# A change to a kernel

A Trainium2 kernel in raw Bass. Each change is traced through the code before it is run; then its result is given, and at the end why.

## The inputs

From the reference program:

~~~python
kernel_name = 'mk_adaln_attn_ffn_d1_seqx_r4_aaa5e3'
~~~

The reference program's inputs, by name, type and shape:

~~~text
x: float32 [64, 64, 256]
cond_64: float32 [64, 64]
fside_16xSxS_0: float32 [16, 64, 64]
mask_BxS_bk0: bool [64, 64]
L0_cond_wt: float32 [8, 256]
L0_cond_wg: float32 [8, 64]
L0_cond_w_gate: float32 [8, 256, 128]
L0_cond_w_up: float32 [8, 256, 128]
L0_cond_w_down: float32 [8, 128, 256]
L0_cond_sw_gate: float32 [256, 256]
L0_cond_sw_up: float32 [256, 256]
L0_cond_sw_down: float32 [256, 256]
L0_attn_Wq: float32 [256, 256]
L0_attn_Wk: float32 [256, 256]
L0_attn_Wv: float32 [256, 256]
L0_attn_Wo: float32 [256, 256]
L0_attn_rel_emb: float32 [32, 16]
L0_cond2_g_in: float32 [256]
L0_cond2_null_attn_bias: float32 [16]
L0_cond2_Wq: float32 [256, 1024]
L0_cond2_Wkv: float32 [256, 128]
L0_cond2_Wo: float32 [1024, 256]
L0_cond2_g_out: float32 [256]
L0_ffn_router_w: float32 [64, 256]
L0_ffn_correction_bias: float32 [64]
L0_ffn_up_w: float32 [64, 256, 128]
L0_ffn_down_w: float32 [64, 128, 256]
L0_ffn_shared_up_w: float32 [256, 512]
L0_ffn_shared_down_w: float32 [512, 256]
~~~

## The kernel

This version passes the check below. Parts that the changes do not touch are left out, as marked.

~~~python
import math
from collections import namedtuple
from contextlib import ExitStack
import numpy as np
import concourse.bass as bass
from concourse import mybir
F32 = mybir.dt.float32
F32R = mybir.dt.float32r
U8 = mybir.dt.uint8
ALU = mybir.AluOpType
ACT = mybir.ActivationFunctionType
AX = mybir.AxisListType
P = 128
SEQS, S, D = 64, 64, 256
T = SEQS * S
NT = T // P
BT = 512
NB = T // BT
TPB = BT // P
SPB = BT // S
C = D // P
# ... lines 22 to 27 left out
H2, DH2 = 16, 64
J2 = H2 // 2
KN = S + 1
# ... lines 31 to 65 left out
    def done(self, ins):
        self.k += 1
        ins.then_inc(self.sem, 1)
        self.eng.wait_ge(self.sem, self.base + self.k)
    def close(self):
        assert self.k == self.per, (self.k, self.per)
def wait(eng, sem, value):
    if not (isinstance(value, int) and value <= 0):
        eng.wait_ge(sem, value)
# ... lines 75 to 83 left out
def build(nc, x, xT, condT, cond, bias2, mask, w1gate, w1up, w1down, wtT, wgT,
# ... lines 85 to 87 left out
    with ctx:
# ... lines 89 to 97 left out
        ps = ctx.enter_context(nc.psum_tensor("ps", [P, 8, 512], F32))
# ... lines 99 to 102 left out
        ident = sb("ident", [P, P])
# ... lines 104 to 106 left out
        wq, wk, wv, wo = (wide[:, A1_FREE + i * C * D:A1_FREE + (i + 1) * C * D].rearrange("p (c n) -> p c n", c=C)
# ... lines 108 to 122 left out
        def make_identity(pool, seen, done):
            pool.memset(ident[:], 0.0).then_inc(seen, 1)
            pool.wait_ge(seen, 1)
            pool.affine_select(out=ident[:], in_=ident[:], compare_op=ALU.not_equal, fill=1.0, base=0,
# ... lines 127 to 141 left out
        def router1():
            ph = ExitStack()
            with ph:
# ... lines 145 to 162 left out
                def _(sp):
# ... lines 164 to 172 left out
                    for dst, src in ((wq, wqT), (wk, wkT), (wv, wvT), (wo, woT)):
                        sp.dma_start(dst, src.rearrange("(c p) n -> p c n", p=P)).then_inc(a1_in, 16)
                    sp.wait_ge(rel_sb, len(runs))
                    sp.dma_start(rel_rows.rearrange("q h r -> h q r"),
                                 reld.unsqueeze(1).to_broadcast([H1, S, REL])).then_inc(rel_out, 16)
# ... lines 178 to 194 left out
                def _(pe):
# ... lines 196 to 198 left out
                    def body(b):
# ... lines 200 to 202 left out
                        pe.matmul(ps[:, 0, :], wg[:],
                                  cT[:, bass.ds(b * SPB, SPB)].unsqueeze(2).to_broadcast([P, SPB, S]),
# ... lines 205 to 207 left out
                        for t in range(TPB):
                            last = pe.transpose(ps[:, 1, t * P:(t + 1) * P], lT[:, t * P:(t + 1) * P], ident[:])
# ... lines 210 to 212 left out
                def _(act):
                    def body(b):
# ... lines 215 to 217 left out
                        act.copy(xh[:, :, bass.ds(b * BT, BT)], feat[:, :, bass.ds(b * BT, BT)]).then_inc(xh_ready, 1)
                    turns(act, NB, body)
                    act.wait_ge(w_in[0], 48)
                    act.copy(wh[:, 0, :], wf[:, 0, :]).then_inc(wh_ready, 1)
# ... lines 222 to 224 left out
                def _(dve):
                    dve.wait_ge(rel_in, 16)
                    for lo, hi, bucket in runs:
                        dve.tensor_copy(reld[:, lo:hi], rel[:, bucket:bucket + 1].to_broadcast([H1, hi - lo])
# ... lines 229 to 240 left out
                    dve.tensor_tensor(s1[:], s1[:], stat[:].unsqueeze(2).to_broadcast([P, NT, E1]),
# ... lines 242 to 245 left out
                    st.done(dve.tensor_tensor(s1[:], s1[:], stat[:].unsqueeze(2).to_broadcast([P, NT, E1]), ALU.mult))
# ... lines 247 to 258 left out
                    dve.tensor_tensor(comb1[:, :, 0:E1], s1[:], stat[:].unsqueeze(2).to_broadcast([P, NT, E1]),
                                      ALU.mult)
                    dve.memset(comb1[:, :, E1:N1], 1.0)
        def experts():
# ... lines 263 to 265 left out
            with ph:
# ... lines 267 to 288 left out
                def _(sp):
                    def body(i):
# ... lines 291 to 293 left out
                        for g in range(NBLK // 8 // (TURNS - 1)):
                            sp.dma_start(slots8[bass.ds(i * (NBLK // 8 // (TURNS - 1)) + g, 1)]
                                         .rearrange("o p b d -> p (o b) d"),
                                         pad_row.unsqueeze(1).to_broadcast([P, 8, ROW])).then_inc(padded, 16)
# ... lines 298 to 336 left out
                def _(act):
                    def weights(pair, w):
                        act.wait_ge(w_in[w], (pair + 1) * 48)
                        wait(act, y_ps, (pair * 2 + w - 1) * NB)
                        act.copy(wh[:, w, :], wf[:, w, :]).then_inc(wh_ready, 1)
                    def body(turn, final):
                        for n in range(PER):
# ... lines 344 to 349 left out
                            act.copy(hh[:, n % 2, :], h[:, n % 2, :]).then_inc(hh_ready, 1)
# ... lines 351 to 399 left out
        def attention1(ph, flat, later):
# ... lines 401 to 404 left out
            PAIRS, RG = H1 // 2, 4
# ... lines 406 to 419 left out
            pT = flat[:, 4096:6144].rearrange("p (w j q) -> p w j q", w=2, j=PAIRS)
# ... lines 421 to 423 left out
            oT = part(2 * C * P).rearrange("p (w c q) -> p w c q", w=2, c=C)
            bst = sb("bst", [P, 6])
# ... lines 426 to 430 left out
            pT_ps, pT_sb, o_ps, oT_sb, yo_ps, added, stats, tile_done = (
                sem(n) for n in ("pT_ps", "pT_sb", "o_ps", "oT_sb", "yo_ps", "added", "stats", "tile_done"))
# ... lines 433 to 454 left out
            def gpsimd_program(pool):
# ... lines 456 to 469 left out
                def keys_apart(b, c):
# ... lines 471 to 473 left out
                    pool.tensor_tensor(kpd[:, b % 2, c], kk.unsqueeze(2).to_broadcast([P, SPB, 2, S]),
                                       own2[:].unsqueeze(1).unsqueeze(3).to_broadcast([P, SPB, 2, S]),
                                       ALU.mult).then_inc(kpd_ready, 1)
                def shift(n):
                    q = sc[:, n % TPB]
                    pool.wait_ge(s_max, n + 1)
                    pool.tensor_tensor(q, q, mx[:, n % TPB].unsqueeze(2).to_broadcast([P, H1, S]),
                                       ALU.subtract).then_inc(s_sh, 1)
                def normalize(n):
                    q = sc[:, n % TPB]
                    pool.wait_ge(r_ready, n + 1)
                    pool.tensor_tensor(q, q, rs[:, n % TPB].unsqueeze(2).to_broadcast([P, H1, S]),
# ... lines 486 to 501 left out
            def tensor_program(pe):
                def item(k):
# ... lines 504 to 507 left out
                    elif i < 2:
                        for t in range(TPB):
                            last = pe.transpose(ps[:, 1, t * P:(t + 1) * P],
                                                acc[:, b * TPB + t, i * P:(i + 1) * P], ident[:])
# ... lines 512 to 538 left out
                def transpose_p(n):
                    pe.wait_ge(p_ready, n + 1)
                    wait(pe, pT_sb, n)
                    for j in range(PAIRS):
                        last = pe.transpose(ps[:, 6 + j // 4, (j % 4) * P:(j % 4 + 1) * P],
                                            sc[:, n % TPB, 2 * j:2 * j + 2, :].rearrange("p h k -> p (h k)"),
                                            ident[:])
                    last.then_inc(pT_ps, 1)
                def outputs(n):
                    b, t = n // TPB, n % TPB
                    pe.wait_ge(pT_sb, n + 1)
# ... lines 550 to 552 left out
                    for c in range(C):
                        for s in range(2):
                            for jj in range(4):
                                j = 4 * c + jj
                                last = pe.matmul(ps[32 * jj:32 * (jj + 1), 0, c * P + s * S:c * P + (s + 1) * S],
                                                 vbd[:, b % 2, t, j, s].rearrange("p h d -> p (h d)"),
                                                 pT[:, n % 2, j, s * S:(s + 1) * S], start=True, stop=True)
                    last.then_inc(o_ps, 1)
                def project(n):
                    pe.wait_ge(oT_sb, n + 1)
                    for c in range(C):
                        last = pe.matmul(ps[:, 0, D:2 * D], oT[:, n % 2, c, :], wo[:, c, :],
# ... lines 565 to 593 left out
            def scalar_program(act):
                def item(k):
# ... lines 596 to 604 left out
                    if i == 0:
                        act.copy(hT[:, 0, :], ps[:, 1, :]).then_inc(item_out, 1)
                    elif i < 4:
                        wait(act, kpd_ready, (b - 1) * C + i - 1)
                        act.copy(kT[:, i - 2, :], ps[:, 1, :]).then_inc(item_out, 1)
# ... lines 610 to 613 left out
                    else:
# ... lines 615 to 617 left out
                        for dst, src in value_parts(b, 0):
                            last = act.copy(dst, src)
# ... lines 620 to 623 left out
                def transposed_p(n):
                    act.wait_ge(pT_ps, n + 1)
                    wait(act, o_ps, n - 1)
                    act.copy(pT[:, n % 2].rearrange("p j q -> p (j q)"), ps[:, 6:8, :].rearrange("p a b -> p (a b)")
                             ).then_inc(pT_sb, 1)
                def output(n):
                    act.wait_ge(o_ps, n + 1)
                    wait(act, yo_ps, n - 1)
                    act.copy(oT[:, n % 2].rearrange("p c q -> p (c q)"), ps[:, 0, 0:C * P]).then_inc(oT_sb, 1)
# ... lines 633 to 651 left out
            def vector_program(dve):
# ... lines 653 to 684 left out
                def projected(n):
# ... lines 686 to 691 left out
                    dve.bn_stats(bst[:], acc[:, n, :]).then_inc(stats, 1)
                    dve.wait_ge(stats, n + 1)
                    dve.bn_aggr(mv1[:, n, :], bst[:]).then_inc(tile_done, 1)
# ... lines 695 to 724 left out
        def attention2(ph, flat):
# ... lines 726 to 734 left out
            wq = piece(C * H2 * DH2).rearrange("p (c n) -> p c n", c=C)
            wkv = sb("wkv", [P, C, 2 * DH2])
            wkk = sb("wkk", [P, C, 2, DH2])
            wo = piece(J2 * D).rearrange("p (j n) -> p j n", j=J2)
            gin = sb("gin", [P, C])
            bias = piece(2 * J2 * KN).rearrange("p (h j k) -> p h j k", h=2, j=J2)
            mask8 = sb("mask8", [P, NT, S], U8)
            madd = piece(NT * KN).rearrange("p (t k) -> p t k", t=NT)
            bm = piece(4 * J2 * KN).rearrange("p (w h j k) -> p w h j k", w=2, h=2, j=J2)
            xb = piece(TPB * D).rearrange("p (t d) -> p t d", t=TPB)
            xT_ = piece(C * BT).rearrange("p (c t) -> p c t", c=C)
            q = piece(J2 * BT).rearrange("p (j t) -> p j t", j=J2)
            k = piece(SPB * KN).rearrange("p (s k) -> p s k", s=SPB)
            v = sb("v", [P, SPB, DH2])
# ... lines 749 to 762 left out
            sc = over([2, 2, 4, KN], False)
            mx = sb("mx", [P, 2, 8])
            rs = sb("rs", [P, 2, 8])
            pT = flat[:, 4096:5120].rearrange("p (a j q) -> p a j q", a=2, j=4)
            pn = flat[:, 5120:6144].rearrange("p (a j h k) -> p a j h k", a=2, j=4, h=2)
            vnull, vminus = sb("vnull", [P, 1]), sb("vminus", [1, DH2])
            oT = over([J2, P])
            bst = sb("bst", [P, 6])
# ... lines 771 to 774 left out
            causal, madd_ready, kk_ready, null_ready, vnull_in = (
                sem(n) for n in ("causal", "madd_ready", "kk_ready", "null_ready", "vnull_in"))
# ... lines 777 to 780 left out
            pT_ps, pT_sb, o_ps, oT_sb, yo_ps, tile_done, dve_step = (
                sem(n) for n in ("pT_ps", "pT_sb", "o_ps", "oT_sb", "yo_ps", "tile_done", "dve_step"))
# ... lines 783 to 785 left out
            before = sb("before", [P, P])
            ones = sb("ones", [P, P])
# ... lines 788 to 832 left out
            att = part(TPB * D).rearrange("p (t d) -> p t d", t=TPB)
# ... lines 834 to 837 left out
            stage = part(TPB * K2 * ROW).rearrange("p (t k r) -> p t k r", t=TPB, k=K2)
            route_in, made, init, eps_added, rooted, zc_ready, z_ready = (
                sem(n) for n in ("route_in", "made", "init", "eps_added", "rooted", "zc_ready", "z_ready"))
            score_ready, sel_ready, rank_read = sem("score_ready"), sem("sel_ready"), sem("rank_read")
            relu_ready, h_ready, sy_done, z_staged, w_staged, tables, tables_out, route_step = (
                sem(n) for n in ("relu_ready", "h_ready", "sy_done", "z_staged", "w_staged",
                                 "tables", "tables_out", "route_step"))
            sent = [sem(f"sent{t}") for t in range(TPB)]
            FILLS = 5
            HB = 2 * TPB
            M = NB * HB
            END = M + 19
            def pieces(b, i):
                r, nxt = b - 1, b + 1
                return (
                    (("Q", b, 1, 2), ("KV", b, 1)),
                    (("Q", b, 1, 3), ("X", nxt, 0), ("D", b - 2, 0)),
                    (("Q", nxt, 0, 0),),
                    (("Z", r, 0), ("Z", r, 1), ("Q", nxt, 0, 1), ("D", b - 2, 1)),
                    (("L", r), ("U", r, 0)),
                    (("U", r, 1), ("Q", nxt, 0, 2), ("Q", nxt, 0, 3), ("KV", nxt, 0)),
                    (("U", r, 2), ("X", nxt, 1), ("U", r, 3)),
                    (("R", r), ("Q", nxt, 1, 0), ("Q", nxt, 1, 1)))[i]
            def present(piece):
                return (1 if piece[0] in ("Q", "KV", "X") else 0) <= piece[1] < NB
            place = {}
            for m in range(END):
                for piece in pieces(m // HB, m % HB):
                    if present(piece):
                        place[piece] = len(place) % 2, len(place) // 2 + 1
            def routed(m):
                return [(r, m - HB * (r + 1)) for r in (m // HB - 1, m // HB - 2, m // HB - 3) if 0 <= r < NB]
            def load(sp):
                sp.dma_start(gin[:], g_in).then_inc(small_in, 16)
                sp.dma_start(wkv[:], wkv2.rearrange("(c p) n -> p c n", p=P)).then_inc(wkv_in, 16)
                for h in range(2):
                    sp.dma_start(bias[0:S, h, :, 0:S],
# ... lines 875 to 881 stand in the diff
                    sp.dma_start(k[h * DH2:(h + 1) * DH2, :, S:KN],
                                 cond[0, :].rearrange("(d o) -> d o", o=1).unsqueeze(1)
                                 .to_broadcast([DH2, SPB, 1])).then_inc(null_ready, 16)
                for h in range(2):
                    sp.dma_start(vnull[h * DH2:(h + 1) * DH2], cond[1, :].rearrange("(d o) -> d o", o=1)
                                 ).then_inc(vnull_in, 16)
                sp.dma_start(vminus[:], cond[1:2, :]).then_inc(vnull_in, 16)
                sp.dma_start(wq, wq2.rearrange("(c p) n -> p c n", p=P)).then_inc(w_in, 16)
                sp.dma_start(wo, wo2.rearrange("(j p) n -> p j n", p=P)).then_inc(wo_in, 16)
                sp.dma_start(goutb[:], g_row.to_broadcast([P, D])).then_inc(route_in, 16)
                sp.dma_start(cb[:], cbias.rearrange("(o e) -> o e", o=1).to_broadcast([P, E2])).then_inc(route_in, 16)
                sp.dma_start(rw[:], rwT.rearrange("(c p) e -> p c e", p=P)).then_inc(route_in, 16)
                for s in range(2):
                    sp.dma_start(mask8[s * S:(s + 1) * S],
                                 mask.rearrange("(t s) k -> s t k", s=2)[s:s + 1]
                                 .to_broadcast([S, NT, S])).then_inc(mask_in, 16)
            def sync_program(sp):
                sp.dma_start(w_su, up2s).then_inc(route_in, 16)
                sp.dma_start(w_sd, down2s).then_inc(route_in, 16)
                sp.wait_ge(tile_done, NT)
                sp.dma_start(w_up, up2).then_inc(w_res, 16)
                sp.wait_ge(z_staged, NT)
                sp.wait_ge(w_staged, NT)
                for bank in range(2):
                    sp.wait_ge(freed[bank], max(count for at_, count in place.values() if at_ == bank))
                sp.dma_start(w_dn[:, 0:EARLY], down2[:, 0:EARLY]).then_inc(wd_in, 16)
                sp.wait_ge(tables, 1)
                sp.dma_start(block_expert.rearrange("(c p) -> p c", p=P).unsqueeze(2), be_i[:].unsqueeze(2)
                             ).then_inc(tables_out, 16)
                sp.wait_ge(tables_out, 16)
            def pool_constants(pool):
                pool.memset(before[:], 1.0).then_inc(made, 1)
                pool.wait_ge(made, 1)
                pool.affine_select(out=before[:], in_=before[:], compare_op=ALU.is_gt, fill=0.0, base=0,
                                   pattern=[[1, P]], channel_multiplier=-1).then_inc(made, 1)
                pool.memset(ones[:], 1.0).then_inc(made, 1)
                pool.iota(ids_i[:], pattern=[[-P * K2, NT], [-1, K2]], base=T * K2, channel_multiplier=-K2
                          ).then_inc(made, 1)
                pool.iota(blk_i[:], pattern=[[P, 3]], base=0, channel_multiplier=1).then_inc(made, 1)
            def causal_bias(pool):
                pool.wait_ge(bias_in, 32)
                for h in range(2):
                    pool.affine_select(out=bias[0:S, h, :, 0:S], in_=bias[0:S, h, :, 0:S], compare_op=ALU.is_ge,
                                       fill=MASKED, base=0, pattern=[[0, J2], [-1, S]], channel_multiplier=1
                                       ).then_inc(causal, 1)
            def gpsimd_program(pool):
                pool.wait_ge(causal, 3)
                pool.wait_ge(bias2_in, 64)
                pool.wait_ge(madd_ready, 1)
                def bias_mask(n):
                    wait(pool, s_add, 2 * (n - 1))
                    pool.tensor_tensor(bm[:, n % 2].rearrange("p h j k -> p (h j) k"),
                                       bias.rearrange("p h j k -> p (h j) k"),
                                       madd[:, n:n + 1, :].to_broadcast([P, H2, KN]),
                                       ALU.add).then_inc(bm_ready, 1)
                def normalize(m):
                    pool.wait_ge(r_ready, m + 1)
                    wait(pool, pT_ps, m - 1)
                    pool.tensor_tensor(pn[:, m % 2].rearrange("p j h k -> p h j k"), sc[:, m % 2, :, :, 0:S],
                                       rs[:, m % 2].rearrange("p (h j) -> p h j", h=2).unsqueeze(3).to_broadcast([P, 2, 4, S]),
# ... lines 942 to 946 left out
                        pool.wait_ge(z_staged, r * TPB + t + 1)
                    for k_ in range(K2 // 2 * (i % 2), K2 // 2 * (i % 2 + 1)):
                        pool.indirect_dma_start(
                            out=x_slots, out_offset=bass.IndirectOffsetOnAxis(ap=sidx[:, t, k_:k_ + 1], axis=0),
                            in_=stage[:, t, k_, :], in_offset=None).then_inc(sent[t], 16)
                bias_mask(0)
                normalize(0)
                bias_mask(1)
                for m in range(END):
                    if m + 1 < M:
                        normalize(m + 1)
                    if m % 2 == 1 and (m + 3) // 2 < NT:
                        bias_mask((m + 3) // 2)
                    for r, age in routed(m):
                        if 11 <= age < 11 + HB:
                            send(r, age - 11)
                for t in range(TPB):
                    pool.wait_ge(sent[t], NB * 16 * K2)
            def tensor_program(pe):
                def ready(*names):
                    for bank in range(2):
                        counts = [place[name][1] for name in names if name in place and place[name][0] == bank]
                        if counts:
                            pe.wait_ge(freed[bank], max(counts))
                def opened(name):
                    bank, count = place[name]
                    wait(pe, freed[bank], count - 1)
                    return ps[:, 4 + bank, :], filled[bank]
                def scores(m):
                    b, i, t, g = m // HB, m % HB, m // 2 % TPB, m % 2
                    if i % 4 == 0:
                        u = i // 4
                        ready(*[("Q", b, u, jj) for jj in range(4)], ("KV", b, u))
                    wait(pe, s_add, m)
                    for jj in range(4):
                        j = 4 * g + jj
# ... lines 983 to 997 stand in the diff
                    pe.wait_ge(pT_sb, m + 1)
                    wait(pe, oT_sb, m)
# ... lines 1000 to 1015 stand in the diff
                    if not present(("X", b, u)):
                        return
                    bank, done = opened(("X", b, u))
                    pe.wait_ge(xb_half, 2 * (b - 1) + u + 1)
                    for c in range(C):
                        for a in range(2):
                            last = pe.transpose(bank[:, (2 * c + a) * P:(2 * c + a + 1) * P],
                                                xb[:, 2 * u + a, c * P:(c + 1) * P], ident[:])
                    last.then_inc(done, 1)
                def keys_values(b, u):
                    if not present(("KV", b, u)):
                        return
                    bank, done = opened(("KV", b, u))
                    ready(("X", b, u))
                    cols = slice(u * 2 * P, (u + 1) * 2 * P)
# ... lines 1031 to 1043 stand in the diff
                        return
                    bank, done = opened(("Q", b, u, jj))
                    ready(("X", b, u))
                    for a in range(2):
                        for c in range(C):
                            last = pe.matmul(bank[:, a * 2 * P:(a + 1) * 2 * P],
                                             wq[:, c, (2 * jj + a) * P:(2 * jj + a + 1) * P],
                                             xT_[:, c, u * 2 * P:(u + 1) * 2 * P], start=(c == 0), stop=(c == C - 1))
                    last.then_inc(done, 1)
                def z_features(r, c):
                    if not present(("Z", r, c)):
                        return
                    bank, done = opened(("Z", r, c))
                    pe.wait_ge(z_ready, r + 1)
                    for t in range(TPB):
                        last = pe.transpose(bank[:, t * P:(t + 1) * P], z[:, r % 2, t, c * P:(c + 1) * P], ident[:])
                    last.then_inc(done, 1)
                def logits(r):
                    if not present(("L", r)):
                        return
                    bank, done = opened(("L", r))
                    ready(("Z", r, 0), ("Z", r, 1))
                    for t in range(TPB):
                        for c in range(C):
                            last = pe.matmul(bank[:, t * E2:(t + 1) * E2], zT[:, c, t * P:(t + 1) * P], rw[:, c, :],
                                             start=(c == 0), stop=(c == C - 1))
                    last.then_inc(done, 1)
                def shared_up(r, i):
                    if not present(("U", r, i)):
                        return
                    bank, done = opened(("U", r, i))
                    for c in range(C):
                        last = pe.matmul(bank, w_su[:, i, c, :], zT[:, c, :], start=(c == 0), stop=(c == C - 1))
                    last.then_inc(done, 1)
                def ranks(r):
                    if not present(("R", r)):
                        return
# ... lines 1081 to 1084 left out
                    for t in range(TPB):
                        last = pe.matmul(bank[:, (t + 1) * E2:(TPB + 1) * E2], ones[:],
                                         sel[:, t:t + 1, :].to_broadcast([P, TPB - t, E2]),
# ... lines 1088 to 1104 left out
                for m in range(END):
# ... lines 1106 to 1109 left out
                        outputs(m - 1)
                    if m + 2 < M:
                        scores(m + 2)
                    if m == HB:
                        pe.wait_ge(route_in, FILLS * 16)
                    if i == 0:
                        queries(b, 1, 2)
                        keys_values(b, 1)
                    elif i == 1:
                        queries(b, 1, 3)
                        features(b + 1, 0)
                        shared_down(b - 2, 0)
                    elif i == 2:
                        queries(b + 1, 0, 0)
                    elif i == 3:
                        z_features(b - 1, 0)
                        z_features(b - 1, 1)
                        queries(b + 1, 0, 1)
                        shared_down(b - 2, 1)
                    elif i == 4:
                        logits(b - 1)
                        shared_up(b - 1, 0)
                    elif i == 5:
                        shared_up(b - 1, 1)
                        queries(b + 1, 0, 2)
                        queries(b + 1, 0, 3)
                        keys_values(b + 1, 0)
                    elif i == 6:
                        shared_up(b - 1, 2)
                        features(b + 1, 1)
                        shared_up(b - 1, 3)
                    else:
                        ranks(b - 1)
                        queries(b + 1, 1, 0)
                        queries(b + 1, 1, 1)
                    if i % 2 == 0 and 0 < m <= M:
# ... lines 1146 to 1153 stand in the diff
                last.then_inc(kk_ready, 1)
                act.wait_ge(vnull_in, 48)
                act.activation(vminus[:], vminus[:], ACT.Copy, scale=-1.0).then_inc(kk_ready, 1)
                act.wait_ge(small_in, 16)
            def scalar_program(act):
                def source(name):
                    bank, count = place[name]
                    act.wait_ge(filled[bank], count)
                    return ps[:, 4 + bank, :], freed[bank]
                def exponential(m):
                    act.wait_ge(s_sh, m + 1)
                    act.activation(sc[:, m % 2], sc[:, m % 2], ACT.Exp).then_inc(e_ready, 1)
# ... lines 1166 to 1177 stand in the diff
                        return
                    act.wait_ge(dev_known, 1 if b < 5 else 2)
                    if ("X", b - 1, u) in place:
                        bank, count = place["X", b - 1, u]
                        act.wait_ge(filled[bank], count)
                    for a in range(2):
                        n = b * TPB + 2 * u + a
                        act.activation(xb[:, 2 * u + a, :], acc[:, n, :], ACT.Identity, bias=negm[:, n:n + 1]
                                       ).then_inc(centred, 1)
                    act.wait_ge(centred, 4 * (b - 1) + 2 * u + 2)
                    for a in range(2):
                        n = b * TPB + 2 * u + a
                        last = act.activation(xb[:, 2 * u + a, :], xb[:, 2 * u + a, :], ACT.Copy, scale=rstd[:, n:n + 1])
                    last.then_inc(xb_half, 1)
                def features(b, u):
                    if not present(("X", b, u)):
                        return
                    src, done = source(("X", b, u))
                    for c in range(C):
                        last = act.activation(xT_[:, c, u * 2 * P:(u + 1) * 2 * P], src[:, c * 2 * P:(c + 1) * 2 * P],
                                              ACT.Copy, scale=gin[:, c:c + 1])
                    last.then_inc(done, 1)
                def keys_values(b, u):
                    if not present(("KV", b, u)):
                        return
                    src, done = source(("KV", b, u))
                    act.copy(k[:, 4 * u:4 * u + 4, 0:S], src[:, 0:2 * P].rearrange("p (s k) -> p s k", s=4))
                    for s in range(2):
                        for h in range(2):
                            last = act.copy(
                                v[h * S:(h + 1) * S, 4 * u:4 * u + 4, :].rearrange("p (t s) d -> p t s d", s=2)[:, :, s, :],
                                src[s * S:(s + 1) * S, 2 * P:2 * P + 2 * DH2].rearrange("p (t d) -> p t d", t=2))
                    last.then_inc(done, 1)
                def queries(b, u, jj):
                    if not present(("Q", b, u, jj)):
                        return
                    src, done = source(("Q", b, u, jj))
                    act.activation(q[:, 2 * jj:2 * jj + 2, u * 2 * P:(u + 1) * 2 * P],
                                   src.rearrange("p (j t) -> p j t", j=2), ACT.Copy, scale=DH2 ** -0.5).then_inc(done, 1)
# ... lines 1217 to 1227 left out
                def z_features_0(r):
                    src, done = source(("Z", r, 0))
                    act.copy(zT[:, 0, :], src).then_inc(done, 1)
# ... lines 1231 to 1240 left out
                def stage_z(r, t):
                    wait(act, sent[t], r * 16 * K2)
                    act.copy(stage[:, t, :, 0:D], z[:, r % 2, t, :].unsqueeze(1).to_broadcast([P, K2, D])
# ... lines 1244 to 1291 left out
                    elif i == 7:
                        queries(b + 1, 1, 0)
                        queries(b + 1, 1, 1)
            def dve_constants(dve):
                dve.wait_ge(made, 5)
                for zero in (free, used, be):
                    dve.memset(zero[:], 0.0)
                dve.memset(nxt[:], 1.0)
                dve.memset(ones64[:], 1.0)
                dve.tensor_copy(blk[:], blk_i[:])
                dve.tensor_copy(ids[:], ids_i[:]).then_inc(init, 1)
                dve.wait_ge(init, 1)
            def mask_terms(dve):
                dve.wait_ge(mask_in, 32)
                dve.memset(madd[:, :, S:KN], 0.0)
                dve.tensor_scalar(madd[:, :, 0:S], mask8[:], 1.0, -MASKED, ALU.subtract, ALU.mult
                                  ).then_inc(madd_ready, 1)
            def normalized(dve, b):
                for t in range(TPB):
                    n = b * TPB + t
                    last = dve.tensor_scalar(xb[:, t, :], acc[:, bass.ds(n, 1), :].rearrange("p o d -> p (o d)"),
                                             mv1[:, bass.ds(n, 1), 0], rstd[:, bass.ds(n, 1)],
                                             ALU.subtract, ALU.mult)
                last.then_inc(xb_ready, 1)
            ITEMS = 4 + J2
            def on_act(i):
                return i in (0, 2) or i >= 4 and i % 2 == 0
            def item_pe(pe, i, out):
                if i < C:
                    pe.wait_ge(xb_ready, 1)
                    for t in range(TPB):
                        last = pe.transpose(out[:, t * P:(t + 1) * P], xb[:, t, i * P:(i + 1) * P], ident[:])
                elif i == 2:
                    pe.wait_ge(kk_ready, 2)
                    pe.wait_ge(made, 3)
                    pe.wait_ge(null_ready, 32)
                    for c in range(C):
# ... lines 1329 to 1340 stand in the diff
                        last = pe.matmul(out, wq[:, c, (i - 4) * P:(i - 3) * P], xT_[:, c, :],
                                         start=(c == 0), stop=(c == C - 1))
                return last
            def item_act(act, i, src):
                if i == 0:
                    return act.activation(xT_[:, 0, :], src, ACT.Copy, scale=gin[:, 0:1])
                if i == 2:
                    return act.copy(k[:, :, 0:S], src.rearrange("p (s k) -> p s k", s=SPB))
                return act.activation(q[:, i - 4, :], src, ACT.Copy, scale=DH2 ** -0.5)
            def item_dve(dve, i, src):
                if i == 1:
                    return dve.tensor_scalar(xT_[:, 1, :], src, gin[:, 1:2], None, ALU.mult)
                if i == 3:
                    for s in range(2):
                        for h in range(2):
                            last = dve.tensor_copy(
                                v[h * S:(h + 1) * S].rearrange("p (t s) d -> p t s d", s=2)[:, :, s, :],
                                src[s * S:(s + 1) * S, 0:TPB * DH2].rearrange("p (t d) -> p t d", t=TPB))
                    return last
                return dve.tensor_scalar(q[:, i - 4, :], src, DH2 ** -0.5, None, ALU.mult)
            def vector_program(dve):
                def shift(m, st):
                    dve.wait_ge(s_ps, m + 1)
                    dve.wait_ge(bm_ready, m // 2 + 1)
                    wait(dve, p_ready, m - 1)
                    dve.tensor_tensor(sc[:, m % 2], ps[:, 2:4, :].rearrange(
                        "p h (j k) -> p h j k", j=4)[:, :, :, 0:KN], bm[:, m // 2 % 2, :, 4 * (m % 2):4 * (m % 2) + 4, :],
                        ALU.add).then_inc(s_add, 1)
                    dve.wait_ge(s_add, m + 1)
                    s_ = sc[:, m % 2].rearrange("p h j k -> p (h j) k")
                    st.done(dve.tensor_reduce(mx[:, m % 2], s_, AX.X, ALU.max))
                    dve.tensor_tensor(s_, s_, mx[:, m % 2].unsqueeze(2).to_broadcast([P, 8, KN]), ALU.subtract
                                      ).then_inc(s_sh, 1)
                def row_sums(m, st):
                    dve.wait_ge(e_ready, m + 1)
                    st.done(dve.tensor_reduce(rs[:, m % 2], sc[:, m % 2].rearrange("p h j k -> p (h j) k"), AX.X, ALU.add))
                    dve.reciprocal(rs[:, m % 2], rs[:, m % 2]).then_inc(r_ready, 1)
                def projected(n, st):
                    r, t = n // TPB, n % TPB
# ... lines 1380 to 1387 stand in the diff
                        wait(dve, z_ready, r)
                        dve.tensor_scalar(sd[:], mvb[:, :, 1], EPS, None, ALU.add).then_inc(eps_added, 1)
                def center_z(r, st):
                    dve.wait_ge(rooted, r + 1)
                    st.done(dve.reciprocal(sd[:], sd[:]))
                    wait(dve, z_staged, (r - 1) * TPB)
                    for t in range(TPB):
                        last = dve.scalar_tensor_tensor(z[:, r % 2, t, :], att[:, t, :], mvb[:, t, 0:1], goutb[:],
                                                        ALU.subtract, ALU.mult)
                    last.then_inc(zc_ready, 1)
                def z_features_1(r):
                    bank, count = place["Z", r, 1]
                    dve.wait_ge(filled[bank], count)
                    dve.tensor_copy(zT[:, 1, :], ps[:, 4 + bank, :]).then_inc(freed[bank], 1)
                def scores_of(r, st):
                    bank, count = place["L", r]
                    dve.wait_ge(freed[bank], count)
                    st.done(dve.tensor_scalar(score[:, r % 2], score[:, r % 2], 1.0, None, ALU.add))
                    st.done(dve.reciprocal(score[:, r % 2], score[:, r % 2]))
                    st.done(dve.tensor_tensor(sfc[:], score[:, r % 2], cb[:].unsqueeze(1).to_broadcast([P, TPB, E2]), ALU.add))
                    grp = sfc[:].rearrange("p t (g e) -> p (t g) e", g=GROUPS)
                    dve.tensor_tensor(hi[:], grp[:, :, 0:4], grp[:, :, 4:8], ALU.max)
                    st.done(dve.tensor_tensor(lo[:], grp[:, :, 0:4], grp[:, :, 4:8], ALU.min))
                    def merge(h_, l_, h_out, l_out, tmp, n):
                        dve.tensor_tensor(h_out, h_[:, :, 0:n], h_[:, :, n:2 * n], ALU.max)
                        dve.tensor_tensor(tmp, h_[:, :, 0:n], h_[:, :, n:2 * n], ALU.min)
                        st.done(dve.tensor_tensor(l_out, l_[:, :, 0:n], l_[:, :, n:2 * n], ALU.max))
                        st.done(dve.tensor_tensor(l_out, l_out, tmp, ALU.max))
                    merge(hi[:], lo[:], hi2[:], lo2[:], t2[:], 2)
                    merge(hi2[:], lo2[:], hi[:, :, 0:1], lo[:, :, 0:1], t2[:, :, 0:1], 1)
                    st.done(dve.tensor_tensor(gs[:].rearrange("p t (g o) -> p (t g) o", o=1), hi[:, :, 0:1],
                                              lo[:, :, 0:1], ALU.add))
                def choose(r, st):
                    grp = sfc[:].rearrange("p t (g e) -> p (t g) e", g=GROUPS)
                    for t in range(TPB):
                        last = dve.max(top8[:, t, :], gs[:, t, :])
# ... lines 1424 to 1429 left out
                    st.done(dve.tensor_tensor(grp, grp, gl[:].rearrange("p t g -> p (t g)").unsqueeze(2)
                                              .to_broadcast([P, GR, 8]), ALU.mult))
# ... lines 1432 to 1439 left out
                def weigh(r, st):
# ... lines 1441 to 1445 left out
                    st.done(dve.tensor_tensor(score[:, r % 2], score[:, r % 2], stat[:].unsqueeze(2).to_broadcast([P, TPB, E2]),
# ... lines 1447 to 1458 left out
                def slots_of_blocks(r, st):
                    rank, tot = ranked[:, 0:TPB, :], ranked[:, TPB, :]
                    def over(ap, shape):
                        return ap.unsqueeze(1).to_broadcast(shape)
# ... lines 1463 to 1471 left out
                def slots_of_rows(r, st):
                    rank, tot = ranked[:, 0:TPB, :], ranked[:, TPB, :]
                    def over(ap, shape):
                        return ap.unsqueeze(1).to_broadcast(shape)
# ... lines 1476 to 1479 left out
                    dve.tensor_tensor(le[:], over(end[:], [P, 3, E2]), blk[:].unsqueeze(2).to_broadcast([P, 3, E2]),
                                      ALU.is_le)
                    st.done(dve.tensor_tensor(fresh[:], blk[:], used[:].to_broadcast([P, 3]), ALU.is_ge))
# ... lines 1483 to 1485 left out
                    st.done(dve.tensor_tensor(fresh[:], blk[:], end[:, E2 - 1:E2].to_broadcast([P, 3]), ALU.is_lt))
# ... lines 1487 to 1558 left out
        def attentions():
            ph = ExitStack()
            with ph:
                flat = ph.enter_context(nc.sbuf_tensor("flat", [P, 8192], F32))
# ... lines 1563 to 1585 left out
        def slot_experts():
            ph = ExitStack()
            with ph:
# ... lines 1589 to 1666 left out
                def _(pe):
                    pe.wait_ge(be_in, 16)
                    regs = [pe.alloc_register(name=f"expert{i}") for i in range(GB)]
                    def turn(n, w, q, live, u):
                        if live(0):
# ... lines 1672 to 1674 left out
                            for b in range(GB):
                                for c in range(C):
                                    last = pe.transpose(ps[:, b // 2, (b % 2 * C + c) * P:(b % 2 * C + c + 1) * P],
                                                        xs[:, w % XR, b, c * P:(c + 1) * P], ident[:])
# ... lines 1679 to 1706 left out
                def _(act):
# ... lines 1708 to 1710 left out
                    def turn(n, w, q, live, u):
                        if live(0):
# ... lines 1713 to 1715 left out
                            for b in range(GB):
                                last = act.copy(up[:, w % 2, b], w_up[:, bass.ds(e[b], 1)].rearrange("p o c m -> p (o c) m"))
                            last.then_inc(up_ready, 1)
                            act.wait_ge(t_ps, n + 1)
                            act.copy(xsT[:, w % 2, 0:2].rearrange("p b c m -> p (b c m)"), ps[:, 0, :]).then_inc(t_act, 1)
# ... lines 1721 to 1872 left out
~~~

## The check

Each version is built for the chip and then run in the instruction-level simulator with its race detector on. The run must end, and the outputs must be finite and agree with the reference within bounds. A version can fail by a data race, a semaphore race, a deadlock, NaN or inf, wrong values, a read of memory that it has not written, or a refusal by the build. The simulator fills memory that was never written with NaN and refuses most reads of bytes that still belong to an earlier tile. The race detector takes semaphore waits and drains, with what follows from them, as order. Queue order serves between TensorE's matmuls and transposes, except in the row-tile case below; on another engine it does not order a compute instruction's write after an earlier compute instruction's read, whatever the distance. It also counts as data races, when nothing orders them, two engines on one PSUM bank and 32-partition quadrant, reads included; two matmuls from different row tiles of one tiling mode into one bank and quadrant; and two Pool instructions in which different Q7 cores both read or both write the same 16 partitions, the cores being counted from each operand's start partition. A wait on an engine's compute instruction covers its earlier compute instructions. Most reads of SBUF or PSUM bytes last written under another tensor's name are refused, padding included.

## Change 1, to the kernel above

~~~diff
--- before.py
+++ after.py
@@ -875,7 +875,7 @@
                                  bias2.rearrange("(j h) q k -> h q j k", h=2)[h]).then_inc(bias_in, 16)
                 for s in range(2):
                     for h in range(2):
-                        sp.dma_start(bias[s * S:(s + 1) * S, h, :, S:KN],
+                        sp.dma_start(bias[s * S:(s + 1) * S, h ^ s, :, S:KN],
                                      nbias.rearrange("(j h) -> h j", h=2)[h:h + 1].unsqueeze(2)
                                      .to_broadcast([S, J2, 1])).then_inc(bias2_in, 16)
                 for h in range(2):
@@ -983,15 +983,15 @@
                         for s in range(2):
                             for h in range(2):
                                 last = pe.matmul(
-                                    ps[s * S:(s + 1) * S, 2 + h, jj * P:jj * P + KN],
+                                    ps[s * S:(s + 1) * S, 2 + (h ^ s), jj * P:jj * P + KN],
                                     q[h * DH2:(h + 1) * DH2, j, t * P + s * S:t * P + (s + 1) * S],
                                     k[h * DH2:(h + 1) * DH2, 2 * t + s, :], start=True, stop=True)
                     last.then_inc(s_ps, 1)
                 def transpose_p(m):
                     pe.wait_ge(p_ready, m + 1)
-                    wait(pe, pT_sb, m - 1)
+                    wait(pe, pT_sb, m)
                     for jj in range(4):
-                        last = pe.transpose(ps[:, 6 + m % 2, jj * P:(jj + 1) * P], pn[:, m % 2, jj].rearrange("p h k -> p (h k)"), ident[:])
+                        last = pe.transpose(ps[:, 6, jj * P:(jj + 1) * P], pn[:, m % 2, jj].rearrange("p h k -> p (h k)"), ident[:])
                     last.then_inc(pT_ps, 1)
                 def outputs(m):
                     t = m // 2 % TPB
@@ -1000,16 +1000,16 @@
                     for s in range(2):
                         for h in range(2):
                             last = pe.matmul(
-                                ps[h * DH2:(h + 1) * DH2, 0, :].rearrange(
-                                    "p (j s q) -> p j s q", j=4, s=2)[:, :, s, :],
-                                v[h * S:(h + 1) * S, 2 * t + s, :], pT[h * S:(h + 1) * S, m % 2, :, s * S:(s + 1) * S],
+                                ps[h * DH2:(h + 1) * DH2, s, 0:D].rearrange("p (j q) -> p j q", j=4),
+                                v[(h ^ s) * S:((h ^ s) + 1) * S, 2 * t + s, :],
+                                pT[(h ^ s) * S:((h ^ s) + 1) * S, m % 2, :, s * S:(s + 1) * S],
                                 start=True, stop=True)
                     last.then_inc(o_ps, 1)
                 def project(n):
                     pe.wait_ge(oT_sb, 2 * n + 2)
                     wait(pe, tile_done, n)
                     for j in range(J2):
-                        last = pe.matmul(ps[:, 1, 0:D], oT[:, j, :], wo[:, j, :],
+                        last = pe.matmul(ps[:, 7, 0:D], oT[:, j, :], wo[:, j, :],
                                          start=(j == 0), stop=(j == J2 - 1))
                     last.then_inc(yo_ps, 1)
                 def features(b, u):
@@ -1031,13 +1031,13 @@
                     for c in range(C):
                         pe.matmul(bank[:, 0:2 * P], wkk[:, c].rearrange("p a d -> p (a d)"), xT_[:, c, cols],
                                   start=(c == 0), stop=(c == C - 1))
+                    pe.matmul(bank[:, 2 * P:2 * P + 2 * DH2], ones[0:1, :],
+                              vminus[:].unsqueeze(1).to_broadcast([1, 2, DH2]), start=True, stop=False)
                     for a in range(2):
                         for c in range(C):
-                            pe.matmul(bank[:, 2 * P + a * DH2:2 * P + (a + 1) * DH2],
-                                      xT_[:, c, (2 * u + a) * P:(2 * u + a + 1) * P],
-                                      wkv[:, c, DH2:2 * DH2], start=(c == 0), stop=False)
-                        last = pe.matmul(bank[:, 2 * P + a * DH2:2 * P + (a + 1) * DH2], ones[0:1, :], vminus[:],
-                                         start=False, stop=True)
+                            last = pe.matmul(bank[:, 2 * P + a * DH2:2 * P + (a + 1) * DH2],
+                                             xT_[:, c, (2 * u + a) * P:(2 * u + a + 1) * P],
+                                             wkv[:, c, DH2:2 * DH2], start=False, stop=(a == 1 and c == C - 1))
                     last.then_inc(done, 1)
                 def queries(b, u, jj):
                     if not present(("Q", b, u, jj)):
@@ -1146,8 +1146,9 @@
                         project(m // 2 - 1)
             def act_constants(act):
                 act.wait_ge(causal, 2)
-                act.copy(bias[S:P, :, :, 0:S].rearrange("p h j k -> p (h j) k"),
-                         bias[0:S, :, :, 0:S].rearrange("p h j k -> p (h j) k")).then_inc(causal, 1)
+                for h in range(2):
+                    last = act.copy(bias[S:P, 1 - h, :, 0:S], bias[0:S, h, :, 0:S])
+                last.then_inc(causal, 1)
                 act.wait_ge(wkv_in, 16)
                 for h in range(2):
                     last = act.copy(wkk[:, :, h, :], wkv[:, :, 0:DH2])
@@ -1166,12 +1167,13 @@
                 def transposed(m):
                     act.wait_ge(pT_ps, m + 1)
                     wait(act, o_ps, m - 1)
-                    act.copy(pT[:, m % 2].rearrange("p j q -> p (j q)"), ps[:, 6 + m % 2, :]).then_inc(pT_sb, 1)
+                    act.copy(pT[:, m % 2].rearrange("p j q -> p (j q)"), ps[:, 6, :]).then_inc(pT_sb, 1)
                 def output(m):
                     g = m % 2
                     act.wait_ge(o_ps, m + 1)
                     wait(act, yo_ps, m // 2)
-                    act.activation(oT[:, 4 * g:4 * g + 4, :].rearrange("p j q -> p (j q)"), ps[:, 0, :], ACT.Identity,
+                    act.activation(oT[:, 4 * g:4 * g + 4, :].rearrange("p j (s q) -> p s j q", s=2),
+                                   ps[:, 0:2, 0:D].rearrange("p s (j q) -> p s j q", j=4), ACT.Identity,
                                    bias=vnull[:, 0:1]).then_inc(oT_sb, 1)
                 def normalized(b, u):
                     if not 1 <= b < NB:
@@ -1329,12 +1331,12 @@
                         last = pe.matmul(out, wkk[:, c].rearrange("p a d -> p (a d)"), xT_[:, c, :],
                                          start=(c == 0), stop=(c == C - 1))
                 elif i == 3:
+                    pe.matmul(out[:, 0:TPB * DH2], ones[0:1, :], vminus[:].unsqueeze(1).to_broadcast([1, TPB, DH2]),
+                              start=True, stop=False)
                     for t in range(TPB):
                         for c in range(C):
-                            pe.matmul(out[:, t * DH2:(t + 1) * DH2], xT_[:, c, t * P:(t + 1) * P],
-                                      wkv[:, c, DH2:2 * DH2], start=(c == 0), stop=False)
-                        last = pe.matmul(out[:, t * DH2:(t + 1) * DH2], ones[0:1, :], vminus[:],
-                                         start=False, stop=True)
+                            last = pe.matmul(out[:, t * DH2:(t + 1) * DH2], xT_[:, c, t * P:(t + 1) * P],
+                                             wkv[:, c, DH2:2 * DH2], start=False, stop=(t == TPB - 1 and c == C - 1))
                 else:
                     pe.wait_ge(w_in, 16)
                     for c in range(C):
@@ -1380,8 +1382,8 @@
                     dve.wait_ge(yo_ps, n + 1)
                     if t == 0:
                         wait(dve, zc_ready, r)
-                    dve.tensor_copy(att[:, t, :], ps[:, 1, 0:D])
-                    st.done(dve.bn_stats(bst[:], ps[:, 1, 0:D]))
+                    dve.tensor_copy(att[:, t, :], ps[:, 7, 0:D])
+                    st.done(dve.bn_stats(bst[:], ps[:, 7, 0:D]))
                     dve.bn_aggr(mvb[:, t, :], bst[:]).then_inc(tile_done, 1)
                     dve.wait_ge(tile_done, n + 1)
                     if t + 1 == TPB:
~~~

### Trace

1. The hunks, in order.
- `load`: the null-key bias of head half `h` goes to slot `h ^ s` of `bias` on partitions `s*S:(s+1)*S`; `bias2_in` unchanged.
- `scores`: the output bank becomes `2 + (h ^ s)`.
- `transpose_p`: bank 6 alone; the wait on `pT_sb` rises from `m - 1` to `m`.
- `outputs`: writes `ps[h*64:(h+1)*64, s, 0:D]`, banks 0 and 1; `v` and `pT` rows are chosen by `h ^ s`.
- `project`: bank 1 becomes bank 7.
- `keys_values` (PE): one `ones x vminus` matmul with `start=True` over columns 256:384, then four matmuls with `start=False`.
- `act_constants`: two copies into slot `1 - h` on partitions 64:128; one `causal` increment.
- `transposed`: reads bank 6.
- `output`: reads `ps[:, 0:2, 0:D]` into a rearranged `oT`.
- `item_pe` `i == 3`: the same seeding over columns 0:256.
- `projected`: DVE reads bank 7.

2. Is the head swap consistent? On partitions 0:64 (`s = 0`) slot equals `h`; on 64:128 (`s = 1`) slot equals `h ^ 1`. Scores for `s = 1, h = 0` land in bank 3, which `shift` reads as slot 1. The copy `bias[S:P, 1 - h] <- bias[0:S, h]` puts head half 0 in slot 1 there, and the DMA puts its null column in slot `0 ^ 1 = 1`. `madd` is broadcast over all 16 heads, so it has no slot. All four (s, slot) null columns are still written, 4 x 16 = 64, matching `pool.wait_ge(bias2_in, 64)`. `causal` counts 2 from Pool plus 1 from `last.then_inc(causal, 1)`, matching the wait for 3, which covers the first copy too.

3. After the transpose, `pT` rows are (slot, key) and columns are (s, query). For `s = 1, h = 0`, rows 64:128 hold slot 1, which is head half 0; the result goes to partitions 0:64 of bank 1. `v` holds the same values on both row halves, because ACT's `keys_values`, and for block 0 DVE's `item_dve` at `i == 3`, copy `src[s*S:(s+1)*S]` into `v[h*S:(h+1)*S]` for both `h`. `output` maps `ps[p, s, j*64+q]` to `oT[p, 4g+j, s*64+q]`, shape [128, 2, 4, 64] on both sides, the layout `project` had before. The ACT read spans two banks with a one-bank step, a form the kernel already uses at `ps[:, 6:8, :]`, and the Trainium skill, page "Advanced Engine Details and Errata", states that trn2 can read several banks in one instruction. The values come out in the old places.

4. Do two row tiles meet in one bank and quadrant in `scores`? Operand rows start at `h*64`, output partitions at `s*64`. Per `jj`:
- (s0,h0): row tile 0, bank 2, partitions 0:64
- (s0,h1): row tile 64, bank 3, partitions 0:64
- (s1,h0): row tile 0, bank 3, partitions 64:128
- (s1,h1): row tile 64, bank 2, partitions 64:128

Each bank and partition half is always written from one row tile, for every `jj` and `m`. The pair in bank 2 differs in row tile but sits on quadrants 0-1 against 2-3.

5. The same question for `outputs`, where the row tile is `(h ^ s)*64`:
- (s0,h0): row 0, bank 0, partitions 0:64
- (s0,h1): row 64, bank 0, partitions 64:128
- (s1,h0): row 64, bank 1, partitions 0:64
- (s1,h1): row 0, bank 1, partitions 64:128

Four distinct bank and half pairs, each fixed to one row tile across `m`. Without the swap bank 1's lower half would come from row 0 and the upper from row 64, also distinct; with it nothing collides either. Moving operand [64, 4, 64] gives 256 columns, inside a bank.

6. Bank 6 single-buffered: can the transpose overwrite what ACT reads? `m = 0`: `wait(pe, pT_sb, 0)` is skipped, `pT_ps` becomes 1, ACT copies, `pT_sb` = 1. `m = 1`: PE waits `pT_sb >= 1`, the copy of trip 0. `m = 32` waits for 32, `m = 63` for 63. The write follows the previous read each time, and the read follows `pT_ps >= m + 1`.

7. Can the tighter wait deadlock? `transposed(m-1)` needs `pT_ps >= m` and `o_ps >= m - 2`. Both come from PE work of earlier trips: `transpose_p(m-1)` and `outputs(m-3)`. PE already waits `pT_sb >= m` in `outputs(m - 1)` on trip `m`. The place of `transpose_p` in the loop (lines 1106 to 1109) and ACT's loop order are left out. If `transpose_p(m)` precedes `outputs(m - 1)` on trip `m`, the new wait is the value the next call waits for anyway, and only the transposes of `m` lie between; `transposed(m-1)` does not need those. No cycle shows in the printed lines.

8. Banks 0 and 1: `outputs(m)` waits `oT_sb >= m`, so `output(m-1)` has read both banks; `output(m)` waits `o_ps >= m + 1`, carried by the last of four matmuls. Does anything else still use bank 1? The DVE reads in `projected` moved to bank 7 with the writer. The printed pieces take `ps[:, 4 + bank, :]`. The banks given as `out` to `item_pe`, and that of `shared_down`, are in left-out lines.

9. Bank 7: `project(n)` waits `tile_done >= n`. `bn_aggr` of trip `n-1` raises it, and it follows both `tensor_copy` and `bn_stats` on DVE, so the wait covers them. For `n = 0` no wait applies; for `n = 31` it is 31. DVE reads after `yo_ps >= n + 1`. ACT no longer reads bank 7 in `attention2`. The `ps[:, 6:8, :]` use in `attention1` belongs to the earlier phase, and banks 6 and 7 were entered from it under the same phase boundary before the change.

10. Does the seeding keep the sums? In `keys_values` the K group finishes in columns 0:256. The seed matmul has output on 128 partitions (`ones[0:1, :]` is [1, 128]), `start=True`. The Trainium skill, page "PSUM — Partial Sum Buffer", says this clears the written bits of the whole bank but not the data, then sets them on the columns written. K data survives and is not added to again. Columns 256:384 hold `-vnull` with bits set; `a = 0` adds `c = 0, 1` into 256:320, `a = 1` into 320:384, with no later `start=True` before ACT reads. In `item_pe` the seed covers 0:256 and `t = 0..3` add into 64 columns each. A zero-step moving operand is a free-dimension step and appears in `router1` and `ranks`.

11. The seed now comes first: are its inputs ready? `vminus` is negated by ACT, raising `kk_ready` to 2; `ones` is the third `made` increment. Item `i == 2` has `pe.wait_ge(kk_ready, 2)` and `pe.wait_ge(made, 3)` on the same engine ahead of `i == 3`. The seed starts at row 0, like the 128-row matmuls beside it, so it is no different row tile. In `keys_values` the bank is guarded by `opened(...)` before it.

12. Weighing. The swap is consistent through bias, scores, probabilities and outputs; each reassigned bank has a wait on its last reader; the seeded groups keep their bits. The riskiest new access is the transpose into single bank 6, closed by `wait(pe, pT_sb, m)`, followed by the mixed row tiles in banks 0 and 1, which stay on separate quadrants. Left-out loop order and bank choices remain the open risk. The forecast is a pass.

Verdict before the run: it passes the check (chance of passing: 77 in 100).

### Result

The version passed the check. It also gave the right result on a Trainium2 chip.

## Why change 1 passed

A near version failed with a data race:

~~~text
PsumBankConflict: PSUM bank conflict (core 0): DVE READ(ps) and the earlier PE WRITE(ps) both use PSUM bank 1, partitions 0-31, and nothing orders them: the earlier instruction is PE instruction #3670 and engine DVE is only synchronized with PE instructions through #3663.
Prior Instruction I-6246 :  PE Matmult out=[dt.float32@ps_set+768:[[4096, 64], [1, 256]]] in=[dt.float32@flat_set+528448:[[8192, 64], [128, 4], [1, 64]], dt.float32@a2_v_set+32960:[[512, 64], [1, 64]]] start_tensor_calc=True stop_tensor_calc=True tile_size=(64, 64) tile_position=(64, 0) 
[cut]
~~~

From that version to this one (the hunks that bear on the fault; one other is left out):

~~~diff
--- before.py
+++ after.py
@@ -990,7 +990,7 @@
                 def transpose_p(m):
                     pe.wait_ge(p_ready, m + 1)
-                    wait(pe, pT_sb, m - 1)
+                    wait(pe, pT_sb, m)
                     for jj in range(4):
-                        last = pe.transpose(ps[:, 6 + m % 2, jj * P:(jj + 1) * P], pn[:, m % 2, jj].rearrange("p h k -> p (h k)"), ident[:])
+                        last = pe.transpose(ps[:, 6, jj * P:(jj + 1) * P], pn[:, m % 2, jj].rearrange("p h k -> p (h k)"), ident[:])
                     last.then_inc(pT_ps, 1)
                 def outputs(m):
@@ -1001,5 +1001,5 @@
                         for h in range(2):
                             last = pe.matmul(
-                                ps[h * DH2:(h + 1) * DH2, s, D:2 * D].rearrange("p (j q) -> p j q", j=4),
+                                ps[h * DH2:(h + 1) * DH2, s, 0:D].rearrange("p (j q) -> p j q", j=4),
                                 v[(h ^ s) * S:((h ^ s) + 1) * S, 2 * t + s, :],
                                 pT[(h ^ s) * S:((h ^ s) + 1) * S, m % 2, :, s * S:(s + 1) * S],
@@ -1010,5 +1010,5 @@
                     wait(pe, tile_done, n)
                     for j in range(J2):
-                        last = pe.matmul(ps[:, 1, 0:D], oT[:, j, :], wo[:, j, :],
+                        last = pe.matmul(ps[:, 7, 0:D], oT[:, j, :], wo[:, j, :],
                                          start=(j == 0), stop=(j == J2 - 1))
                     last.then_inc(yo_ps, 1)
@@ -1168,5 +1168,5 @@
                     act.wait_ge(pT_ps, m + 1)
                     wait(act, o_ps, m - 1)
-                    act.copy(pT[:, m % 2].rearrange("p j q -> p (j q)"), ps[:, 6 + m % 2, :]).then_inc(pT_sb, 1)
+                    act.copy(pT[:, m % 2].rearrange("p j q -> p (j q)"), ps[:, 6, :]).then_inc(pT_sb, 1)
                 def output(m):
                     g = m % 2
@@ -1383,6 +1383,6 @@
                     if t == 0:
                         wait(dve, zc_ready, r)
-                    dve.tensor_copy(att[:, t, :], ps[:, 1, 0:D])
-                    st.done(dve.bn_stats(bst[:], ps[:, 1, 0:D]))
+                    dve.tensor_copy(att[:, t, :], ps[:, 7, 0:D])
+                    st.done(dve.bn_stats(bst[:], ps[:, 7, 0:D]))
                     dve.bn_aggr(mvb[:, t, :], bst[:]).then_inc(tile_done, 1)
                     dve.wait_ge(tile_done, n + 1)
~~~

The change makes `outputs` write two banks, `ps[h * DH2:(h + 1) * DH2, s, ...]`, so `s = 1` enters bank 1, which in the passing kernel held the `project` result while `outputs` stayed in bank 0.

The near version left `project` and DVE at `ps[:, 1, 0:D]` and put `outputs` beside them at `D:2 * D`. The message's matmul is the `s = 1, h = 0` one: `ps_set+768` is 512 + 256, bank 1 column 256, with `tile_position=(64, 0)`. The DVE read is cut from the message; it is likely the `tensor_copy` or `bn_stats` of `projected`. DVE waits there on `yo_ps`, which covers PE through #3663, not the later #3670, and `outputs` waits only on `pT_sb` and `oT_sb`.

The rule is in the message and in the Trainium skill, page "PSUM — Partial Sum Buffer", which agree: two engines on one bank and quadrant collide even at disjoint columns. The near version on a chip is not run.

This version moves the projection to `ps[:, 7, 0:D]` for PE and DVE, guarded by `wait(pe, tile_done, n)` and `yo_ps`. Bank 7 is freed by putting the transposes in bank 6 alone, where `wait(pe, pT_sb, m)` orders each write after the previous ACT copy.

The trace in hindsight. Steps 8 and 9 decided it: step 8 asked what else used bank 1 and found the DVE reads moved to bank 7, the very conflict the near version met. Step 12 ranked bank 6 as riskiest and named bank 1 only for its row tiles, not for the DVE read that the near version collided with. Step 7 rested on left-out loop order, step 8 on left-out bank choices for `item_pe` and `shared_down`, and step 9 assumed an unprinted phase boundary after `attention1`. The pass settles these three doubts for the check, and the chip run gave the right result.

To carry over. When a matmul output is spread into a further PSUM bank, list every engine that touches that bank and quadrant, whatever the columns, and find the wait that orders each pair. If another engine's read has no such wait, free columns in the bank do not make it safe.
